# A change to a kernel

A Trainium2 kernel in raw Bass. Each change is traced through the code before it is run; then its result is given, and at the end why.

## The inputs

From the reference program:

~~~python
kernel_name = 'mk_gnn_ffn_d2_gnn_r16_5e4a3f'
~~~

The reference program's inputs, by name, type and shape:

~~~text
x: float32 [3125, 256]
src: int32 [53125]
dst: int32 [53125]
L0_gnn_Wl0: float32 [256, 512]
L0_gnn_bl0: float32 [512]
L0_gnn_Wr0: float32 [256, 512]
L0_gnn_gamma0: float32 [512]
L0_gnn_beta0: float32 [512]
L0_gnn_Wl1: float32 [512, 512]
L0_gnn_bl1: float32 [512]
L0_gnn_Wr1: float32 [512, 512]
L0_gnn_gamma1: float32 [512]
L0_gnn_beta1: float32 [512]
L0_gnn_Wl2: float32 [512, 256]
L0_gnn_bl2: float32 [256]
L0_gnn_Wr2: float32 [512, 256]
L0_gnn_gamma2: float32 [256]
L0_gnn_beta2: float32 [256]
L0_ffn_W_fx: float32 [256, 512]
L0_ffn_b_fx: float32 [512]
L0_ffn_W_x: float32 [256, 512]
L0_ffn_b_x: float32 [512]
L0_ffn_W_slice: float32 [64, 64]
L0_ffn_b_slice: float32 [64]
L0_ffn_W_q: float32 [64, 64]
L0_ffn_W_k: float32 [64, 64]
L0_ffn_W_v: float32 [64, 64]
L0_ffn_W_out: float32 [512, 256]
L0_ffn_b_out: float32 [256]
L0_ffn_temperature: float32 [1, 8, 1, 1]
L1_gnn_W1: float32 [256, 256]
L1_gnn_b1: float32 [256]
L1_gnn_W2: float32 [256, 256]
L1_gnn_b2: float32 [256]
L1_gnn_a: float32 [1]
L1_ffn_Wr: float32 [256, 8]
L1_ffn_br: float32 [8]
L1_ffn_ln_g: float32 [8, 256]
L1_ffn_ln_b: float32 [8, 256]
L1_ffn_W1: float32 [8, 256, 1024]
L1_ffn_b1: float32 [8, 1024]
L1_ffn_W2: float32 [8, 1024, 256]
L1_ffn_b2: float32 [8, 256]
~~~

## The kernel

This version passes the check below. Parts that the changes do not touch are left out, as marked.

~~~python
import concourse.bass as bass
from concourse import mybir
from contextlib import ExitStack, contextmanager
P = 128
N = 3125
EDGES = 53125
F = 256
HID = 512
T = -(-N // P)
TAIL = N - (T - 1) * P
BT = 5
NB = T // BT
BC = BT * P
TURNS = 3
XT = -(-TURNS * BT * BC // (2 * 256))
HB = BC // 2
EC = -(-EDGES // P)
GQ = 8
# ... lines 19 to 24 stand in the diff
LN_SCALE = 1024.0
BN_BOUND = 56.0
HEADS, DH, G = 8, 64, 64
EXPERTS, EH = 8, 1024
CAP = 256
CHUNKS = (2 * N + EXPERTS * (CAP - 1)) // CAP
SLOTS = CHUNKS * CAP
CT = CAP // P
SC = SLOTS // P
TR = 4 * P
EK = EH // P
EV = EK + 4
fp32, fp16, i32, u32 = mybir.dt.float32, mybir.dt.float16, mybir.dt.int32, mybir.dt.uint32
ALU, ACT, AX = mybir.AluOpType, mybir.ActivationFunctionType, mybir.AxisListType
class Order:
    def __init__(self, eng, sem):
        self.eng, self.sem, self.base, self.n, self.turn, self.per = eng, sem, 0, 0, None, 0
    def mark(self, ins):
        ins.then_inc(self.sem, 1)
        self.n += 1
    def settle(self):
        if self.turn is None:
            self.eng.wait_ge(self.sem, self.base + self.n)
        else:
            self.eng.wait_ge(self.sem, self.turn * self.per + (self.base + self.n))
    @contextmanager
    def loop(self, count, per):
        self.base, self.n = self.base + self.n, 0
        with self.eng.Fori(0, count) as i:
# ... lines 54 to 58 left out
    def loop_from(self, first, end, per):
        self.base, self.n = self.base + self.n - first * per, 0
        with self.eng.Fori(first, end) as i:
# ... lines 62 to 64 left out
        self.base, self.n, self.turn = self.base + end * per, 0, None
def build(nc, x, src, dst, w, out):
    ctx = ExitStack()
    with ctx:
        def sb(name, shape, dt=fp32):
            return ctx.enter_context(nc.sbuf_tensor(name, shape, dt))
        def sem(name):
            return ctx.enter_context(nc.semaphore(name))
        def dram(name, shape, dt):
            return nc.dram_tensor(name, shape, dt, kind="Internal").ap()
# ... lines 75 to 82 stand in the diff
        x_sum = dram("x_sum", (T * P + TR, F), fp32)
        evec_rows = dram("expert_vectors", (EXPERTS, P, EV), fp32)
        ring = sb("ring", [P, 8192])
        harena = sb("harena", [P, 12864])
        tarena = sb("tarena", [P, 4 * T * P + 2 * T])
        xrows = sb("xrows", [P, T, F])
        wl = sb("wl", [P, 2048])
        wr = sb("wr", [P, 2048])
        feat = sb("feat", [P, 4, BC])
        late = sb("late", [P, T * P])
# ... lines 93 to 97 left out
        ident16 = sb("ident16", [P, P], fp16)
        ones = sb("ones", [P, P])
        ones16 = sb("ones16", [P, P], fp16)
# ... lines 101 to 109 left out
        vec = [sb(f"vec{l}", [P, 3, 4]) for l in range(3)]
# ... lines 111 to 114 left out
        chunk = [ring[:, :].bitcast(fp16)[:, q * BT * BC:(q + 1) * BT * BC].rearrange("p (s c) -> p s c", s=BT)
                 for q in range(NB)]
        chunk_flat = [ring[:, :].bitcast(fp16)[:, q * BT * BC:(q + 1) * BT * BC] for q in range(NB)]
        h16 = harena[:, :].bitcast(fp16)
        def halves(d):
            return (runs(h16[:, 0:T * d], a=T), runs(h16[:, T * d:2 * T * d], a=T))
        tfeat = tarena[:, 0:4 * T * P].rearrange("p (f n) -> p f n", f=4)
        zeros16 = tarena[:, :].bitcast(fp16)[:, 0:AROW]
        deginv = late[:, :]
        ps = ctx.enter_context(nc.psum_tensor("ps", [P, 8, 512], fp32))
        ps16 = ps[:, :, :].bitcast(fp16)
        turned_rows16 = xrows[:, :, :].rearrange("p t c -> p (t c)").bitcast(fp16)
        turned = [runs(turned_rows16[:, s * BT * BC:(s + 1) * BT * BC], a=BT) for s in range(TURNS)]
        eint = harena[:, 6432:6432 + 3 * EC].bitcast(i32).rearrange("p (a c) -> p a c", a=3)
        eflt = harena[:, 7680:7680 + 4 * EC].rearrange("p (a c) -> p a c", a=4)
        keyT = harena[0:EC // GQ, 9344:9344 + GE]
        ekey = ring[:, 0:EC]
        espare = ring[:, EC:2 * EC]
        eweight = ring[:, 832:832 + 2 * GE - P]
        weight_ps = ps[:, 4:8, :].rearrange("p k c -> p (k c)")[:, 0:2 * GE - P]
        krow = ring[:, 2752:2752 + LOOK * GE].rearrange("p (a c) -> p a c", a=LOOK)
        ejunk = [late[:, q * GE // 2:(q + 1) * GE // 2].bitcast(fp16) for q in range(6)] + [
            ring[:, 6848 + q * GE // 2:6848 + (q + 1) * GE // 2].bitcast(fp16) for q in range(GQ - 6)]
        ecount = ring[:, 7872:7872 + 4 * GQ].rearrange("p (a c) -> p a c", a=4)
        eshift = ring[:, 7904:7904 + 4 * GQ].rearrange("p (a c) -> p a c", a=4)
        eidx = ring[:, 7936:7936 + 4 * GQ].bitcast(i32).rearrange("p (a c) -> p a c", a=4)
        evalue = ring[:, 7968:7968 + 4 * GQ].bitcast(fp16)[:, 0:4 * GQ].rearrange("p (a c) -> p a c", a=4)
        etrash_i = ring[:, 8000:8000 + GQ].bitcast(i32)
        etrash = ring[:, 8008:8008 + GQ]
# ... lines 144 to 156 left out
        stage_rows = runs(harena[:, 6432:6432 + T * F], a=T)
# ... lines 158 to 180 left out
        zrows, negrows = (runs(harena[:, T * (F + 2) // 2 + k * BT * F:T * (F + 2) // 2 + (k + 1) * BT * F], a=BT) for k in range(2))
        urows = runs(harena[:, 0:BT * F], a=BT)
        conv_halves = []
        for k in range(2):
            c0 = k * T * (2 * F + 2)
            conv_halves.append((runs(h16[:, c0:c0 + T * (F + 2)], a=T), runs(h16[:, c0 + T * (F + 2):c0 + T * (2 * F + 2)], a=T)))
# ... lines 187 to 193 left out
        xn = runs(tarena[:, T * F:2 * T * F], a=T)
        hot_lane = runs(tarena[:, 0:2 * T * P], a=2 * T)
# ... lines 196 to 199 left out
        xin = [runs(harena[:, 4096 + s * CT * F:4096 + (s + 1) * CT * F], a=CT) for s in range(2)]
        xeT = [runs(harena[:, 5120 + s * 2 * CAP:5120 + (s + 1) * 2 * CAP], a=2) for s in range(2)]
        yrow = [runs(harena[:, 6170 + s * CT * F:6170 + (s + 1) * CT * F], a=CT) for s in range(2)]
# ... lines 203 to 219 left out
        past = harena[:, 9920:9921]
        slot_node, slot_gate = (harena[:, 10464 + k * SC:10464 + (k + 1) * SC] for k in range(2))
        slot_pad = harena[:, 10464 + 2 * SC:10464 + 3 * SC]
        from_row, to_row = (harena[:, 10464 + k * SC:10464 + (k + 1) * SC].bitcast(i32) for k in (3, 4))
        const_i = harena[:, 10784:10784 + P].bitcast(i32)
        node_i = harena[:, 10912:10912 + T].bitcast(i32)
        trash_i = harena[:, 10944:10944 + SC].bitcast(i32)
        total, ends, starts = (harena[:, 9928 + k * EXPERTS:9928 + (k + 1) * EXPERTS] for k in range(3))
        chunks_i = harena[:, 9960:9960 + EXPERTS].bitcast(i32)
# ... lines 229 to 240 stand in the diff
        dve_order, pool_order = sem("dve_order"), sem("pool_order")
        ln_var, ln_std, bn_done = map(sem, ("ln_var", "ln_std", "bn_done"))
        sc_col, sc_row, sc_pow, sc_all, sc_ready = map(sem, ("scale_columns", "scale_across", "scale_power", "scale_spread", "scale_ready"))
        ad_turned = [sem(f"ad_turned{s}") for s in range(TURNS)]
        ad_out = [sem(f"ad_stored{s}") for s in range(TURNS)]
        def fresh(tag, *names):
            return [sem(f"{tag}_{n}") for n in names]
        ent = [fresh(f"in{l}", "rows", "hi", "lo", "tps", "tcopied", "rps", "rdone") for l in range(3)] + [fresh("in3", "rows", "lo", "tps")]
        agg = [fresh(f"agg{l}", "mean", "ops", "odone") for l in range(3)]
        deg, degdone = fresh("agg0", "deg", "degdone")
        first_summed = sem("first_features_summed")
        late_w = sem("late_weights_in")
# ... lines 253 to 261 left out
        row_in = [sem(f"chunk_rows_in{s}") for s in range(2)]
        e_in = [sem(f"chunk_vectors_in{s}") for s in range(2)]
        w1_in = [sem(f"expert_W1_in{s}") for s in range(2)]
        w2e_in = [sem(f"expert_W2_in{s}") for s in range(2)]
# ... lines 266 to 268 left out
        def nodes(b):
            return bass.ds(b * BC, BC)
# ... lines 271 to 296 left out
        DIMS = [(2, 4), (4, 4), (4, 2)]
        PASSES = [1, 2, 1]
        FIRST = [0, NB, 3 * NB, 4 * NB]
        @block.sync
        def _(sp):
            sp.wait_ge(filled, 2)
            cut = (P - 1) * EC
            for a, e in ((0, src), (1, dst)):
                for p0, p1 in ((0, 112), (112, P - 1)):
                    sp.dma_start(eint[p0:p1, a, :], e[p0 * EC:p1 * EC].rearrange("(p c) -> p c", c=EC)).then_inc(edges_in, 16)
# ... lines 307 to 313 stand in the diff
                sp.dma_start(krow[:, s, :], key_rows[s * GE:(s + 1) * GE].partition_broadcast(P)).then_inc(krow_in[s], 16)
            with sp.Fori(0, NG // LOOK - 1) as i:
# ... lines 316 to 327 stand in the diff
            for s in range(TURNS):
                sp.wait_ge(ad_out[s], 16 * len(range(s, NB * NB, TURNS)))
            sp.dma_start(xrows[:, 0:XT, :], x[0:XT * P, :].rearrange("(t p) d -> p t d", p=P)).then_inc(x_in, 16)
            for c in range(4):
                with sp.Fori(0, NB) as b:
                    load_chunks(at if c % 2 == 0 else ad, b, b + (FIRST[3] + c * NB + 1))
            for q in range(NB):
                sp.wait_ge(chunk_used[q], FIRST[3] + 4 * NB + 1)
            sp.wait_ge(r_act, 2)
            for k0, k1, c0 in ((0, EK, 0), (EK, EK + 2, 64), (EK + 2, EV, 80)):
                sp.dma_start(evec_rows[:, :, k0:k1].rearrange("e p k -> p e k"),
                             evec[:, c0:c0 + EXPERTS * (k1 - k0)].rearrange("p (e k) -> p e k", e=EXPERTS), allow_slow_non_contiguous=True).then_inc(moe_stored, 16)
# ... lines 340 to 354 left out
            with sp.Fori(1, CHUNKS // 2) as g:
# ... lines 356 to 363 left out
            for b in range(NB):
                r = slice(b * BC, min((b + 1) * BC, N))
# ... lines 366 to 368 left out
        def _(pool):
            o = Order(pool, pool_order)
            nc.gpsimd.memset(eint[:, 0:2, :], T * P - 1).then_inc(filled, 1)
            nc.gpsimd.memset(xrows[:, T - 1, :], 0.0).then_inc(filled, 1)
            for q in range(NB):
                pool.sem_inc(chunk_used[q], 1)
# ... lines 375 to 377 left out
            o.mark(nc.gpsimd.memset(eweight, float(GE + 1)))
# ... lines 379 to 383 left out
            o.mark(nc.gpsimd.iota(etrash_i, pattern=[[P, GQ]], base=ASIZE, channel_multiplier=1))
# ... lines 385 to 387 left out
            o.mark(nc.gpsimd.affine_select(out=tri[:, :], in_=tri[:, :], compare_op=ALU.is_gt, fill=0.0, base=0,
                                           pattern=[[1, P]], channel_multiplier=-1))
            o.mark(nc.gpsimd.affine_select(out=rowmask[:, T - 1:T], in_=rowmask[:, T - 1:T], compare_op=ALU.is_gt, fill=0.0,
                                           base=TAIL, pattern=[[0, 1]], channel_multiplier=-1))
            o.mark(nc.gpsimd.tensor_copy(lane[:, :], const_i))
            o.mark(nc.gpsimd.tensor_copy(node_no[:, :], node_i))
            o.mark(nc.gpsimd.tensor_copy(trash_row[:, :], trash_i))
            o.mark(nc.gpsimd.affine_select(out=eweight, in_=eweight, compare_op=ALU.is_gt, fill=1.0, base=GE - P,
                                           pattern=[[-1, 2 * GE - P]], channel_multiplier=1))
# ... lines 397 to 411 stand in the diff
            pool.dma_start(wl2, w["L0_gnn_Wl1"].rearrange("(d p) f -> p d f", p=P)).then_inc(wl1_in, 16)
            pool.wait_ge(ent[1][5], NB * 8 + 1)
            pool.dma_start(wr3, w["L0_gnn_Wr2"].rearrange("(d p) f -> p d f", p=P)).then_inc(w2_in, 16)
            pool.dma_start(wl3, w["L0_gnn_Wl2"].rearrange("(d p) f -> p d f", p=P)).then_inc(w2_in, 16)
            pool.wait_ge(chunk_used[NB - 1], FIRST[3] + 1)
            pool.wait_ge(agg[2][0], 2 * NB + 2)
            pool.dma_start(wout, w["L0_ffn_W_out"].rearrange("(h c) o -> c h o", c=DH)).then_inc(late_w, 16)
            pool.dma_start(wfx, w["L0_ffn_W_fx"].rearrange("(d p) f -> p d f", p=P)).then_inc(late_w, 16)
            for k, name in enumerate("qkv"):
# ... lines 421 to 433 left out
            with pool.Fori(0, NB) as b:
# ... lines 435 to 443 left out
            with pool.Fori(0, NB) as b:
# ... lines 445 to 450 left out
            pool.sem_inc(y_used, 2)
            def gather_rows(c):
                for i in range(CT):
                    j = c * CT + i
                    nc.gpsimd.indirect_dma_start(out=xin[c % 2][:, i, :], out_offset=None, in_=xn_rows,
                                                 in_offset=bass.IndirectOffsetOnAxis(ap=from_row[:, j:j + 1], axis=0)).then_inc(row_in[c % 2], 16)
# ... lines 457 to 462 left out
            for c in range(CHUNKS):
# ... lines 464 to 467 left out
                for i in range(CT):
                    j = c * CT + i
                    nc.gpsimd.indirect_dma_start(out=x_sum, out_offset=bass.IndirectOffsetOnAxis(ap=to_row[:, j:j + 1], axis=0),
                                                 in_=yrow[c % 2][:, i, :], in_offset=None, compute_op=ALU.add).then_inc(y_added, 16)
                pool.wait_ge(y_added, 16 * CT * (c + 1))
                pool.sem_inc(y_used, 1)
        @block.scalar
        def _(act):
            def wait(s, value):
                act.wait_ge(s, value)
                if not isinstance(value, int):
                    act.nop(nofuse=True)
            for l in range(3):
                act.sem_inc(ent[l][1], 1)
                act.sem_inc(ent[l][4], 1)
# ... lines 483 to 489 stand in the diff
            act.dma_start(wsl, w["L0_ffn_W_slice"]).then_inc(fold_in, 16)
            act.dma_start(bxT, w["L0_ffn_b_x"].rearrange("(h c) -> c h", c=DH), allow_slow_non_contiguous=True).then_inc(fold_in, 16)
            act.dma_start(temp_row, w["L0_ffn_temperature"].rearrange("a h b c -> a (h b c)")).then_inc(fold_in, 16)
            act.dma_start(bsl_row, w["L0_ffn_b_slice"].rearrange("(a g) -> a g", a=1)).then_inc(fold_in, 16)
            act.wait_ge(zero_ready, 1)
# ... lines 495 to 500 stand in the diff
            def bn_sqrt(k, n):
                wait(ln_var, k)
                nc.scalar.activation(bn_k[:, 1, 0:n], bn_k[:, 0, 0:n], ACT.Sqrt).then_inc(ln_std, 1)
            def products_done(b, fo):
                rps, rdone = ent[0][5:7]
                wait(rps, b * 4 + (fo + 2))
                k = 2 * (fo % 2)
                nc.scalar.activation(two(tfeat[:, fo, nodes(b)]), ps[:, k:k + 2, 0:HB],
                                     ACT.Identity, bias=vec[0][:, 0, fo:fo + 1]).then_inc(rdone, 1)
            def half_nodes(b, h):
                return bass.ds(b * BC + h * HB, HB)
            def half_relu(l, b, h):
                nfo = DIMS[l][1]
                if not isinstance(b, int) or b > 0:
                    wait(ent[l][5], (b - 1) * (2 * nfo) + ((h + 1) * nfo + 1))
                for f in range(4):
                    nc.scalar.activation(feat[:, f, h * HB:(h + 1) * HB], tfeat[:, f, half_nodes(b, h)], ACT.Relu,
                                         bias=bn_k[:, 3, f:f + 1], scale=bn_k[:, 0, f:f + 1]).then_inc(ent[l][0], 1)
            def half_done(l, b, h):
                nfo = DIMS[l][1]
                rps, rdone = ent[l][5:7]
                for fo in range(nfo):
                    n = h * nfo + fo
                    wait(rps, b * (2 * nfo) + (n + 2))
# ... lines 525 to 532 stand in the diff
            with act.Fori(0, NB) as b:
                for i in range(BT):
                    wait(rows, b * BT + (i + 1))
                    nc.scalar.activation(hh[:, bass.ds(b * BT + i, 1), :], urow[:, i:i + 1, :], ACT.Copy, scale=LN_SCALE).then_inc(hi, 1)
                wait(tps, b + 2)
                wait(rps, b * 4 + 1)
# ... lines 539 to 544 stand in the diff
                wait(ad_turned[s], 16 * BT * (n // TURNS + 1))
                act.dma_start(ad[:, sb_, db * BT * BC:(db + 1) * BT * BC], turned[s].rearrange("p i c -> p (i c)")).then_inc(ad_out[s], 16)
            def turn_adjacency(first, end):
                for n in range(first, end):
                    sb_, db, s = n // NB, n % NB, n % TURNS
                    if n >= TURNS:
                        wait(ad_out[s], 16 * (n // TURNS))
                    for j in range(BT):
                        t = sb_ * BT + j
                        act.dma_start_transpose(turned[s][:, :, j * P:(j + 1) * P], at[:, db, t * BC:(t + 1) * BC]).then_inc(ad_turned[s], 16)
# ... lines 555 to 558 left out
            for l in (1, 2):
                rows, hi, lo, tps, tcopied, rps, rdone = ent[l]
                nfo = DIMS[l][1]
                hh, _ = halves(HID)
                wait(bn_done, l)
                wait(sc_ready, l)
                def high_rows(b, tiles):
                    for i in tiles:
                        wait(tps, b * BT + (i + 2))
# ... lines 568 to 583 left out
                with act.Fori(1, NB - 1) as b:
# ... lines 585 to 589 left out
                if l == 1:
                    wait(c_sum, 1)
                    nc.scalar.activation(w3norm, ps[:, 7, 200:201], ACT.Sqrt, scale=float(HID)).then_inc(c_norm, 1)
            rows, lo, tps = ent[3]
            wait(bn_done, 3)
            with act.Fori(0, NB) as b:
                wait(tps, b * BT + 1)
# ... lines 597 to 599 left out
            act.sem_inc(f_tcp, 1)
            act.sem_inc(f_swc, 2)
            for s in (conv[2], r_tcp, e_gelu):
                act.sem_inc(s, 1)
            ln_sqrt(5)
            def transposed_copy(b, i, tps, tcp, bank, columns, base=0):
                wait(tps, b * BT + (base + BT + i + 1))
                nc.scalar.activation(columns, ps[:, bank, 0:F].rearrange("p (f c) -> p f c", f=2), ACT.Copy).then_inc(tcp, 1)
            def f_copy(t, i):
                wait(f_tps, t + 1)
                nc.scalar.activation(feat[:, 0:2, i * P:(i + 1) * P], ps[:, 7, 0:F].rearrange("p (f c) -> p f c", f=2), ACT.Copy).then_inc(f_tcp, 1)
            def f_exps(t, i):
                wait(f_sub, t + 2)
                nc.scalar.activation(logit[:, i % 3, :], logit[:, i % 3, :], ACT.Exp).then_inc(f_exp, 1)
            def f_weights(t, i):
                wait(f_used, t + (BT + 1))
                nc.scalar.activation(tfeat[:, :, bass.ds(t * P, P)], ps[:, 2 + i % 2, :].rearrange("p (k c) -> p k c", k=4), ACT.Copy).then_inc(f_swc, 1)
            three_stages(act.Fori(1, NB), f_copy, f_exps, f_weights)
            wait(f_dve, 7)
            nc.scalar.activation(att, att, ACT.Exp, scale=DH ** -0.5).then_inc(f_act, 1)
            wait(f_swc, T + 2)
            with act.Fori(0, NB) as b:
                for i in range(BT):
                    wait(f_rps, b * BT + (i + 1))
                    nc.scalar.activation(feat[:, :, i * P:(i + 1) * P], tfeat[:, :, bass.ds(b * BC + i * P, P)], ACT.Copy).then_inc(f_slot, 1)
            ln_sqrt(6)
            wait(c_sum, 2)
            nc.scalar.activation(wnorm, ps[:, 7, 200:202], ACT.Sqrt, scale=float(F)).then_inc(c_norm, 1)
            def conv_rows(k):
                _, tps, tcp, xps, hi, _ = conv
                def copy(t, i):
                    wait(tps, t + (k * T + BT + 1))
                    nc.scalar.activation(feat[:, 0:2, i * P:(i + 1) * P], ps[:, i % 2, 0:F].rearrange("p (f c) -> p f c", f=2), ACT.Copy).then_inc(tcp, 1)
                def high(t, i):
                    wait(xps, t + (k * T + 1))
                    nc.scalar.activation(conv_halves[0][0][:, bass.ds(t, 1), 0:F], ps[:, 2 + i % 2, 0:F].unsqueeze(1), ACT.Copy, scale=sc[:, 0:1]).then_inc(hi, 1)
                wait(sc_ready, 3 + k)
                three_stages(act.Fori(1, NB), copy, high, nothing)
            for c in range(4):
                if c == 0:
                    wait(c_ones, 2)
                if c % 2 == 0:
                    conv_rows(c // 2)
                    with act.Fori(0, NB) as b:
                        for i in range(BT):
                            wait(c_deg, b * BT + (c // 2 * T + i + 1))
                            nc.scalar.activation(conv_halves[1][0][:, bass.ds(b * BT + i, 1), 0:F], ps[:, i, 0:F].unsqueeze(1),
                                                 ACT.Copy, scale=rdeg[:, i:i + 1]).then_inc(c_hi, 1)
            with act.Fori(0, NB) as b:
                blk = bass.ds(b * BT, BT)
                for k in range(2):
                    wait(ln_var, b * 2 + (7 + k))
# ... lines 652 to 654 left out
                wait(e_xn, b * BT + BT)
                act.dma_start(xn_rows[bass.ds(b * BC, BC), :].rearrange("(t p) d -> p t d", p=P), xn[:, blk, :]).then_inc(xn_stored, 16)
            wait(r_dve, 1)
            nc.scalar.activation(gate2, gate2, ACT.Exp).then_inc(r_act, 1)
            wait(r_pe, 1)
            nc.scalar.activation(evec, ps[:, 6, 0:96], ACT.Copy).then_inc(r_act, 1)
            with act.Fori(0, CHUNKS // 2) as g:
                for s in range(2):
                    for k in range(EK):
                        wait(e_hps, g * (2 * EK) + (s * EK + k + 1))
                        nc.scalar.activation(hT[s][:, k, :], ps[:, k % 4, 0:CAP], ACT.Gelu, bias=evc[s][:, k:k + 1]).then_inc(e_gelu, 1)
        @block.vector
        def _(dve):
            o = Order(dve, dve_order)
            V = nc.vector
            V.memset(zeros16, 0.0).then_inc(zero_ready, 1)
            for s in (ent[0][2], ent[1][2], ent[2][2], ent[3][1], degdone):
                dve.sem_inc(s, 1)
            for l in range(3):
                dve.sem_inc(agg[l][0], 2)
                dve.sem_inc(agg[l][2], 1)
            def step(ins):
                o.mark(ins)
                o.settle()
            dve.wait_ge(edges_in, 16 * 6)
            step(V.tensor_scalar(eint[:, 2, :], eint[:, 0, :], 7, None, ALU.arith_shift_right))
            o.mark(V.tensor_copy(eflt[:, 0:3, :], eint[:, 0:3, :]))
            o.settle()
            step(V.tensor_scalar(eflt[:, 3, :], eflt[:, 1, :], float(BC), None, ALU.is_ge))
            for k in range(2, NB):
                step(V.scalar_tensor_tensor(out=eflt[:, 3, :], in0=eflt[:, 1, :], scalar=float(k * BC), in1=eflt[:, 3, :], op0=ALU.is_ge, op1=ALU.add))
# ... lines 686 to 707 stand in the diff
            for d in range(2):
                V.tensor_tensor(wxs[:, d, :].rearrange("p (h g) -> p h g", h=HEADS), ps[:, 5 + d, :].rearrange("p (h g) -> p h g", h=HEADS),
                                rtemp.unsqueeze(2).to_broadcast([P, HEADS, G]), ALU.mult).then_inc(fold_dve, 1)
            o.settle()
            o.mark(V.tensor_tensor(slice_bias[:, :].rearrange("p (h g) -> p h g", h=HEADS), bias_raw.rearrange("p (h g) -> p h g", h=HEADS),
                                   rtemp[0:1, :].unsqueeze(2).to_broadcast([1, HEADS, G]), ALU.mult))
            dve.wait_ge(fold_dve, 5)
            step(V.tensor_copy(weight_ps, eweight))
            def norm_variance(tiles):
# ... lines 717 to 730 left out
            def layernorm_stats(k):
                o.settle()
                norm_variance(slice(0, T))
# ... lines 734 to 744 left out
                dve.wait_ge(sc_all, k)
                step(V.tensor_scalar(sc[:, 1:2], ps[:, 7, P:P + 1], 2.0 ** -13, None, ALU.mult))
                V.reciprocal(sc[:, 0:1], sc[:, 1:2]).then_inc(sc_ready, 1)
            def bn_bound(l):
                o.mark(V.scalar_tensor_tensor(out=amax[:, 0:4], in0=vec[l][:, 1, :], scalar=-1.0, in1=vec[l][:, 1, :], op0=ALU.mult, op1=ALU.max))
                o.mark(V.scalar_tensor_tensor(out=amax[:, 4:8], in0=vec[l][:, 2, :], scalar=-1.0, in1=vec[l][:, 2, :], op0=ALU.mult, op1=ALU.max))
                o.settle()
                step(V.scalar_tensor_tensor(out=amax[:, 0:4], in0=amax[:, 0:4], scalar=BN_BOUND, in1=amax[:, 4:8], op0=ALU.mult, op1=ALU.add))
            def edges_of(i, first):
# ... lines 754 to 760 stand in the diff
                        ins = V.scalar_tensor_tensor(out=ejunk[q], in0=krow[:, s, :], scalar=key1, in1=weight_ps[:, GE - P - q * P:2 * GE - P - q * P],
                                                     op0=ALU.is_equal, op1=ALU.mult, accum_out=ecount[:, s, q:q + 1])
                    ins.then_inc(compared, 1)
                    four = slice(g * GQ, g * GQ + GQ) if first else bass.ds(i * (LOOK * GQ) + s * GQ, GQ)
                    dve.wait_ge(compared, (s + 1) if first else i * LOOK + (s + 1))
                    step(V.scalar_tensor_tensor(out=eshift[:, s, :], in0=ecount[:, s, :], scalar=float(GE + 1), in1=espare[:, four], op0=ALU.is_ge, op1=ALU.mult))
                    o.mark(V.tensor_scalar(evalue[:, s, :], ecount[:, s, :], float(GE), None, ALU.min))
                    V.tensor_tensor(eidx[:, s, :], eshift[:, s, :], ekey[:, four], ALU.add).then_inc(idx_ready, 1)
            dve.wait_ge(x_in, 32)
# ... lines 770 to 776 left out
            with o.loop_from(1, NB + 1, 2 * LOOK) as i:
# ... lines 778 to 788 left out
            with o.loop_from(NB + 1, NG // LOOK, 2 * LOOK) as i:
                edges_of(i, False)
            for l in range(3):
                nfi, nfo = DIMS[l]
# ... lines 793 to 797 left out
                def aggregated(b, width):
# ... lines 799 to 807 left out
                    for k in range(np_):
                        for j in range(2):
                            if j == 0:
                                dve.wait_ge(first_summed, b * np_ + (FIRST[l] + k + 1))
                            else:
                                dve.wait_ge(chunk_used[NB - 1], b * np_ + (FIRST[l] + k + 2))
# ... lines 814 to 823 left out
                    for fo in range(nfo):
                        dve.wait_ge(odone, b * nfo + (fo + 2))
                        for h in range(2):
                            c = HB if h == 0 else width
                            o.mark(V.bn_stats(bn_st[:, fo, bass.ds(b * 2 + h, 1), :].rearrange("p a s -> p (a s)"),
                                              tfeat[:, fo, bass.ds(b * BC + h * HB, c)]))
                with o.loop(NB - 1, 2 * nfo + (1 if l == 0 else 0)) as b:
                    aggregated(b, HB)
                aggregated(NB - 1, N - (NB - 1) * BC - HB)
# ... lines 833 to 844 left out
                step(V.tensor_tensor(bn_k[:, 0, 0:nfo], bn_k[:, 2, 0:nfo], vec[l][:, 1, 0:nfo], ALU.mult))
                step(V.tensor_tensor(bn_k[:, 1, 0:nfo], bn_mv[:, 0:nfo, 0], bn_k[:, 0, 0:nfo], ALU.mult))
                V.tensor_tensor(bn_k[:, 3, 0:nfo], vec[l][:, 2, 0:nfo], bn_k[:, 1, 0:nfo], ALU.subtract).then_inc(bn_done, 1)
                if l == 0:
# ... lines 849 to 853 left out
                    with dve.Fori(0, NB) as b:
# ... lines 855 to 859 left out
                elif l == 1:
# ... lines 861 to 867 left out
                    with dve.Fori(0, NB) as b:
# ... lines 869 to 873 left out
                else:
                    rows, lo, tps = ent[3]
                    dve.wait_ge(x_in, 48)
# ... lines 877 to 885 left out
            dve.sem_inc(f_sub, 1)
            dve.sem_inc(f_x, 1)
            dve.sem_inc(c_read, BT)
            dve.sem_inc(conv[5], 1)
            dve.sem_inc(r_lgc, 1)
            dve.sem_inc(e_y, 2)
            dve.wait_ge(ent[3][1], T + 1)
            dve.wait_ge(chunk_used[NB - 1], FIRST[3] + 1)
# ... lines 894 to 928 left out
            for k, part in enumerate((qT, kT, vS)):
                V.tensor_copy(part, ps[0:DH, 1 + k, :]).then_inc(f_dve, 1)
# ... lines 931 to 944 left out
            for k in range(2):
                half = slice(k * DH, (k + 1) * DH)
# ... lines 947 to 978 left out
            def edge_degree(b, c, i):
                if i < BT - 1:
                    dve.wait_ge(c_bank, b * (BT - 1) + (c * NB * (BT - 1) + i + 1))
                else:
                    dve.wait_ge(chunk_used[NB - 1], b + (FIRST[3] + c * NB + 2))
# ... lines 984 to 994 left out
            three_stages(dve.Fori(1, NB), conv_normal, nothing, conv_low(0))
            for c in range(4):
                if c == 2:
# ... lines 998 to 1001 left out
                    three_stages(dve.Fori(1, NB), nothing, nothing, conv_low(1))
# ... lines 1003 to 1147 left out
            with dve.Fori(0, CHUNKS // 2 - 1) as g:
# ... lines 1149 to 1152 left out
            expert_rows(CHUNKS - 1, CHUNKS // 2 * 16, 1)
            chunk_out(CHUNKS - 2, 0)
            chunk_out(CHUNKS - 1, 1)
        @block.tensor
        def _(pe):
            M = nc.tensor.matmul
            pe.sem_inc(ent[3][2], 1)
            for l in range(3):
                pe.sem_inc(ent[l][3], 1)
                pe.sem_inc(ent[l][5], 1)
# ... lines 1163 to 1174 stand in the diff
                    ins = nc.tensor.transpose(ps[0:DH, 1 + n // 4, (n % 4) * P:(n % 4 + 1) * P], wx_in[:, d, h * DH:(h + 1) * DH], ident[:, :])
            ins.then_inc(fold_pe, 1)
            pe.wait_ge(fold_dve, 1)
            M(ps[:, 7, 0:HEADS], ones[0:1, :], rtemp[0:1, :], start=True, stop=True).then_inc(fold_pe, 1)
            pe.wait_ge(fold_dve, 3)
            for d in range(2):
                for h in range(HEADS):
                    M(ps[:, 5 + d, h * G:(h + 1) * G], wxT[:, h, d * P:(d + 1) * P], wsl, start=True, stop=True)
            for h in range(HEADS):
                ins = M(ps[0:1, 7, h * G:(h + 1) * G], bxT[:, h:h + 1], wsl, start=True, stop=True)
            ins.then_inc(fold_pe, 1)
# ... lines 1186 to 1194 left out
            def half_products(l, b, h, weights):
                nfo = DIMS[l][1]
# ... lines 1197 to 1200 left out
                    for d in range(4):
                        ins = M(ps[:, 4 + n % 4, 0:HB], weights[:, d, fo * P:(fo + 1) * P], feat[:, d, h * HB:(h + 1) * HB], start=(d == 0), stop=(d == 3))
                    ins.then_inc(rps, 1)
            def enter_block(l, b, tile_rows, weights):
                rows, _, lo = ent[l][0:3]
                for h, tiles in ((0, (0, 1)), (1, (2, 3, 4))):
                    pe.wait_ge(rows, b * 8 + (4 * h + 4))
                    for i in tiles:
                        pe.wait_ge(lo, b * BT + (2 if i == 4 else 1))
# ... lines 1210 to 1216 stand in the diff
                pe.wait_ge(ent[0][6], b * 4 + 1)
                for i in range(BT):
                    for f in range(2):
                        c = i * P
                        ins = nc.tensor.transpose(ps[:, 2 * f + c // 512, c % 512:c % 512 + P], urow[:, i, f * P:(f + 1) * P], ident[:, :])
                ins.then_inc(tps, 1)
                pe.wait_ge(tcopied, b + 2)
                products(b)
            def aggregate(l, b, k, width, at_rows=None):
                n = b * PASSES[l] + (FIRST[l] + k)
                hh, hl = halves(width)
# ... lines 1228 to 1234 stand in the diff
                        if l == 0 and f == 0:
                            if t == 0:
                                pe.wait_ge(degdone, b + 1)
                            if s == 0:
                                for j in range(BT):
                                    for h in range(2):
                                        ins = M(ps[:, 4 + h, 0:HB], ones16[:, :], chunk[q][:, j, h * HB:(h + 1) * HB],
                                                start=(t + j == 0), stop=(t + j == T - 1))
                                if q == NB - 1:
# ... lines 1244 to 1246 left out
                        for part in (hh, hl):
                            for h in range(2):
                                ins = M(ps[:, 2 * f + h, 0:HB], part[:, t, (2 * k + f) * P:(2 * k + f + 1) * P], chunk[q][:, s, h * HB:(h + 1) * HB],
                                        start=(t == 0 and part is hh), stop=(t == T - 1 and part is hl))
                        if t == T - 1 and f == 0:
                            ins.then_inc(first_summed, 1)
                    ins.then_inc(chunk_used[q], 1)
# ... lines 1254 to 1262 left out
                        for d in range(nfi):
                            ins = M(ps[:, k + h, 0:HB], wl2[:, d, fo * P:(fo + 1) * P], feat[:, d, h * HB:(h + 1) * HB],
                                    start=(d == 0), stop=(d == nfi - 1))
                    ins.then_inc(ops, 1)
            def half_scale(k):
                pe.wait_ge(sc_col, k)
                M(ps[0:1, 7, 0:P], sc[:, 2:3], ident[:, :], start=True, stop=True).then_inc(sc_row, 1)
                pe.wait_ge(sc_pow, k)
                M(ps[:, 7, P:P + 1], ones[0:1, :], sc1[:, 2:3], start=True, stop=True).then_inc(sc_all, 1)
# ... lines 1272 to 1278 stand in the diff
            pe.wait_ge(agg[0][2], NB * 4 + 1)
            half_scale(1)
            rows, hi, lo, tps, tcopied, rps, rdone = ent[1]
            pe.wait_ge(wr1_in, 16)
            pe.wait_ge(sc_ready, 1)
            def turned_rows(i):
                for f in range(4):
                    ins = nc.tensor.transpose(ps[:, i % 4, f * P:(f + 1) * P], feat[:, f, i * P:(i + 1) * P], ident[:, :])
                ins.then_inc(ent[1][3], 1)
            with pe.Fori(0, NB) as b:
# ... lines 1289 to 1292 left out
            with pe.Fori(0, NB) as b:
# ... lines 1294 to 1307 left out
            with pe.Fori(0, NB) as b:
# ... lines 1309 to 1311 left out
            with pe.Fori(0, NB) as b:
# ... lines 1313 to 1315 left out
            with pe.Fori(0, NB) as b:
# ... lines 1317 to 1322 left out
            pe.sem_inc(f_used, BT)
            pe.sem_inc(f_rps, BT)
            pe.sem_inc(conv[1], BT)
            pe.sem_inc(r_tps, BT)
            pe.sem_inc(e_yps, 2)
# ... lines 1328 to 1352 left out
            three_stages(pe.Fori(1, NB), f_turn, f_logits, f_tokens)
# ... lines 1354 to 1357 left out
            def head(h):
                return slice(h * G, (h + 1) * G)
# ... lines 1360 to 1391 left out
            with pe.Fori(0, NB) as b:
# ... lines 1393 to 1404 left out
            def conv_rows(k):
# ... lines 1406 to 1418 left out
                three_stages(pe.Fori(1, NB), turn, product, nothing)
# ... lines 1420 to 1422 left out
            def conv_sums(b, c):
                hh, hl = conv_halves[c % 2]
                for q in range(NB):
                    pe.wait_ge(chunk_in[q], b * 16 + 16 * (FIRST[3] + c * NB + 1))
# ... lines 1427 to 1436 left out
                    ins.then_inc(chunk_used[q], 1)
            for c in range(4):
# ... lines 1439 to 1442 left out
                if c < 3:
                    with pe.Fori(0, NB) as b:
# ... lines 1445 to 1465 left out
            with pe.Fori(1, NB) as b:
# ... lines 1467 to 1504 left out
            with pe.Fori(0, CHUNKS // 2 - 1) as g:
# ... lines 1506 to 1532 left out
~~~

## The check

Each version is built for the chip and then run in the instruction-level simulator with its race detector on. The run must end, and the outputs must be finite and agree with the reference within bounds. A version can fail by a data race, a semaphore race, a deadlock, NaN or inf, wrong values, a read of memory that it has not written, or a refusal by the build. The simulator fills memory that was never written with NaN and refuses most reads of bytes that still belong to an earlier tile.

## Change 1, to the kernel above

~~~diff
--- before.py
+++ after.py
@@ -19,6 +19,7 @@
 GE = GQ * P
 NG = EC // GQ
 LOOK = 4
+GROUP = GQ * 16
 AROW = T * BC
 ASIZE = NB * P * AROW
 EPS = 1e-5
@@ -75,8 +76,10 @@
         def runs(ap, **k):
             return ap.rearrange("p (a b) -> p a b", **k)
         at_flat = dram("at_counts", (ASIZE + GE, 1), fp16)
+        odd_flat = dram("odd_counts", (ASIZE + GE, 1), fp16)
         ad_flat = dram("ad_counts", (ASIZE, 1), fp16)
         at = at_flat[0:ASIZE, :].rearrange("(b p r) a -> p b (r a)", b=NB, p=P)
+        odd = odd_flat[0:ASIZE, :].rearrange("(b p r) a -> p b (r a)", b=NB, p=P)
         ad = ad_flat.rearrange("(b p r) a -> p b (r a)", b=NB, p=P)
         key_rows = dram("key_rows", (EC * P,), fp32)
         xn_rows = dram("xn_rows", (T * P, F), fp32)
@@ -229,12 +232,13 @@
         chunk_no_i = harena[0:1, 9968:9968 + CHUNKS].bitcast(i32)
         chunk_no, chunk_of = harena[0:1, 10000:10000 + CHUNKS], harena[0:1, 10032:10032 + CHUNKS]
         passed = harena[0:1, 10064:10064 + CHUNKS * EXPERTS].rearrange("p (c e) -> p c e", c=CHUNKS)
-        consts_ready, filled, edges_in, x_in, zero_ready, zeroed, vec_in = map(sem, (
-            "consts_ready", "filled", "edges_in", "x_in", "zero_ready", "zeroed", "vec_in"))
+        consts_ready, filled, edges_in, x_in, zero_ready, zeroed = map(sem, (
+            "consts_ready", "filled", "edges_in", "x_in", "zero_ready", "zeroed"))
         fold_in, fold_pe, fold_dve = map(sem, ("fold_in", "fold_pe", "fold_dve"))
-        keyT_psum, keyT_ready, key_ready, key_stored = map(sem, ("keyT_psum", "keyT_ready", "key_ready", "key_stored"))
+        keys_dve, key_stored = map(sem, ("keys_dve", "key_stored"))
         krow_in = [sem(f"krow_in{s}") for s in range(LOOK)]
-        compared, idx_ready, scattered = map(sem, ("compared", "idx_ready", "scattered"))
+        compared, idx_ready, even_added, odd_added, groups_landed = map(sem, ("compared", "idx_ready", "even_groups_added", "odd_groups_added", "groups_landed"))
+        sum_out = [sem(f"sums_stored{k}") for k in range(2)]
         chunk_in = [sem(f"chunk_in{q}") for q in range(NB)]
         chunk_used = [sem(f"chunk_used{q}") for q in range(NB)]
         w0_in, wr1_in, wl1_in, w2_in = map(sem, ("first_weights_in", "wr1_in", "wl1_in", "w2_in"))
@@ -307,7 +311,7 @@
                 sp.dma_start(eint[P - 1:P, a, 0:EDGES - cut], e[cut:EDGES].rearrange("(p c) -> p c", p=1)).then_inc(edges_in, 16)
             sp.dma_start(xrows[:, 0:T - 1, :], x[0:(T - 1) * P, :].rearrange("(t p) d -> p t d", p=P)).then_inc(x_in, 16)
             sp.dma_start(xrows[0:TAIL, T - 1, :], x[(T - 1) * P:N, :]).then_inc(x_in, 16)
-            sp.wait_ge(keyT_ready, 1)
+            sp.wait_ge(keys_dve, 2)
             sp.dma_start(key_rows.rearrange("(q r n) -> r q n", q=GQ, n=P), keyT.rearrange("r (q n) -> r q n", q=GQ)).then_inc(key_stored, 16)
             sp.wait_ge(key_stored, 16)
             for s in range(LOOK):
@@ -316,12 +320,22 @@
                 for s in range(LOOK):
                     sp.wait_ge(compared, LOOK * i + (s + 1))
                     sp.dma_start(krow[:, s, :], key_rows[bass.ds(i * (LOOK * GE) + (s + LOOK) * GE, GE)].partition_broadcast(P)).then_inc(krow_in[s], 16)
-            sp.wait_ge(scattered, NG * GQ * 16)
+            sp.wait_ge(even_added, (NG + LOOK) // 2 * GROUP)
+            sp.wait_ge(odd_added, (NG - LOOK) // 2 * GROUP)
             def load_chunks(table, b, done):
                 for q in range(NB):
                     sp.wait_ge(chunk_used[q], done)
                     sp.dma_start(chunk_flat[q], table[:, bass.ds(b, 1), q * BT * BC:(q + 1) * BT * BC].rearrange("p o e -> p (o e)")).then_inc(chunk_in[q], 16)
-            for l in range(3):
+            for n in range(NB * NB):
+                b, q = n // NB, n % NB
+                part = slice(q * BT * BC, (q + 1) * BT * BC)
+                sp.wait_ge(chunk_used[q], b + 1)
+                if n >= NB:
+                    sp.wait_ge(sum_out[(n - NB) % 2], 16 * ((n - NB) // 2 + 1))
+                sp.dma_start(chunk_flat[q], at[:, b, part]).then_inc(chunk_in[q], 16)
+            for k in range(2):
+                sp.wait_ge(sum_out[k], 16 * len(range(k, NB * NB, 2)))
+            for l in range(1, 3):
                 with sp.Fori(0, NB) as b:
                     for k in range(PASSES[l]):
                         load_chunks(at, b, b * PASSES[l] + (FIRST[l] + k + 1))
@@ -397,15 +411,40 @@
             o.settle()
             nc.gpsimd.tensor_copy(ident16[:, :], ident[:, :]).then_inc(consts_ready, 1)
             pool.wait_ge(zeroed, 16 * (NB + 1))
-            with pool.Fori(0, NG // LOOK) as i:
+            def add_group(s, table, added):
+                for q in range(GQ):
+                    nc.gpsimd.indirect_dma_start(
+                        out=table, out_offset=bass.IndirectOffsetOnAxis(ap=eidx[:, s, q:q + 1], axis=0),
+                        in_=evalue[:, s, q:q + 1], in_offset=None, compute_op=ALU.add).then_inc(added, 16)
+            for s in range(LOOK):
+                pool.wait_ge(idx_ready, s + 1)
+                add_group(s, at_flat, even_added)
+                pool.wait_ge(even_added, (s + 1) * GROUP)
+                pool.sem_inc(groups_landed, 1)
+            pool.wait_ge(zeroed, 2 * 16 * (NB + 1))
+            for s in range(LOOK):
+                pool.wait_ge(idx_ready, LOOK + s + 1)
+                if s == 2:
+                    pool.wait_ge(even_added, (LOOK + 1) * GROUP)
+                    pool.sem_inc(groups_landed, 1)
+                if s == 3:
+                    pool.wait_ge(odd_added, GROUP)
+                    pool.sem_inc(groups_landed, 1)
+                add_group(s, at_flat if s % 2 == 0 else odd_flat, even_added if s % 2 == 0 else odd_added)
+            with pool.Fori(2, NG // LOOK) as i:
                 for s in range(LOOK):
                     pool.wait_ge(idx_ready, LOOK * i + (s + 1))
+                    if s % 2 == 0:
+                        pool.wait_ge(even_added, i * (LOOK // 2 * GROUP) + (2 + s // 2) * GROUP)
+                    else:
+                        pool.wait_ge(odd_added, i * (LOOK // 2 * GROUP) + (s // 2 - 2) * GROUP)
+                    pool.sem_inc(groups_landed, 1)
                     pool.nop(nofuse=True)
-                    for q in range(GQ):
-                        nc.gpsimd.indirect_dma_start(
-                            out=at_flat, out_offset=bass.IndirectOffsetOnAxis(ap=eidx[:, s, q:q + 1], axis=0),
-                            in_=evalue[:, s, q:q + 1], in_offset=None, compute_op=ALU.add).then_inc(scattered, 16)
-                    pool.wait_ge(scattered, i * (LOOK * GQ * 16) + (s + 1) * (GQ * 16))
+                    add_group(s, at_flat if s % 2 == 0 else odd_flat, even_added if s % 2 == 0 else odd_added)
+            for n in range(NB * NB):
+                b, q = n // NB, n % NB
+                pool.wait_ge(chunk_in[q], 32 * b + 16)
+                pool.dma_start(runs(chunk_flat[q], a=2), runs(odd[:, b, q * BT * BC:(q + 1) * BT * BC], a=2), accum_op=ALU.add).then_inc(chunk_in[q], 16)
             pool.wait_ge(ent[0][5], NB * 4 + 1)
             pool.dma_start(wr2, w["L0_gnn_Wr1"].rearrange("(d p) f -> p d f", p=P)).then_inc(wr1_in, 16)
             pool.wait_ge(agg[0][1], NB * 4 + 1)
@@ -483,7 +522,7 @@
                 act.sem_inc(ent[l][6], 1 if l == 0 else 4)
             for l in range(3):
                 for k, name in enumerate(("bl", "gamma", "beta")):
-                    act.dma_start(vec[l][:, k, 0:DIMS[l][1]], w[f"L0_gnn_{name}{l}"].rearrange("(f p) -> p f", p=P), allow_slow_non_contiguous=True).then_inc(vec_in, 16)
+                    act.dma_start(vec[l][:, k, 0:DIMS[l][1]], w[f"L0_gnn_{name}{l}"].rearrange("(f p) -> p f", p=P), allow_slow_non_contiguous=True).then_inc(w0_in, 16)
             act.dma_start(wr2[:, 0:2, :], w["L0_gnn_Wr0"].rearrange("(d p) f -> p d f", p=P)).then_inc(w0_in, 16)
             act.dma_start(wl2[:, 0:2, :], w["L0_gnn_Wl0"].rearrange("(d p) f -> p d f", p=P)).then_inc(w0_in, 16)
             act.dma_start(wx_in, w["L0_ffn_W_x"].rearrange("(d p) f -> p d f", p=P)).then_inc(fold_in, 16)
@@ -495,6 +534,10 @@
             for b in range(NB):
                 act.dma_start(at[:, b, :], zeros16).then_inc(zeroed, 16)
             act.dma_start(at_flat[ASIZE:ASIZE + GE, :].rearrange("(p n) a -> p (n a)", p=P), zeros16[:, 0:GE // P]).then_inc(zeroed, 16)
+            act.wait_ge(zeroed, 16 * (NB + 1))
+            for b in range(NB):
+                act.dma_start(odd[:, b, :], zeros16).then_inc(zeroed, 16)
+            act.dma_start(odd_flat[ASIZE:ASIZE + GE, :].rearrange("(p n) a -> p (n a)", p=P), zeros16[:, 0:GE // P]).then_inc(zeroed, 16)
             def ln_sqrt(k):
                 wait(ln_var, k)
                 nc.scalar.activation(ln_s[:, :], ln_r[:, :], ACT.Sqrt).then_inc(ln_std, 1)
@@ -525,8 +568,8 @@
                     nc.scalar.activation(tfeat[:, fo, half_nodes(b, h)], ps[:, 4 + n % 4, 0:HB],
                                          ACT.Identity, bias=vec[l][:, 0, fo:fo + 1]).then_inc(rdone, 1)
             ln_sqrt(1)
-            wait(vec_in, 16 * 9)
-            wait(zeroed, 16 * (NB + 1))
+            wait(w0_in, 16 * 11)
+            wait(zeroed, 2 * 16 * (NB + 1))
             wait(fold_dve, 5)
             rows, hi, lo, tps, tcopied, rps, rdone = ent[0]
             hh, _ = halves(F)
@@ -539,6 +582,14 @@
                 nc.scalar.activation(feat[:, 0:2, :], ps[:, 0:4, :].rearrange("p (f k) c -> p f (k c)", f=2)[:, :, 0:BC], ACT.Copy).then_inc(tcopied, 1)
                 for fo in range(4):
                     products_done(b, fo)
+            for n in range(NB * NB):
+                b, q = n // NB, n % NB
+                wait(chunk_in[q], 32 * b + 32)
+                if n >= 2:
+                    wait(sum_out[n % 2], 16 * (n // 2))
+                act.dma_start(at[:, b, q * BT * BC:(q + 1) * BT * BC], chunk_flat[q]).then_inc(sum_out[n % 2], 16)
+            for k in range(2):
+                wait(sum_out[k], 16 * len(range(k, NB * NB, 2)))
             bn_sqrt(2, 4)
             def store_turned(n):
                 sb_, db, s = n // NB, n % NB, n % TURNS
@@ -686,22 +737,22 @@
             step(V.tensor_scalar(ekey, eflt[:, 0, :], float(AROW), None, ALU.mult))
             step(V.scalar_tensor_tensor(out=ekey, in0=eflt[:, 2, :], scalar=float(BC - P * AROW), in1=ekey, op0=ALU.mult, op1=ALU.add))
             step(V.scalar_tensor_tensor(out=ekey, in0=eflt[:, 3, :], scalar=float(P * AROW - BC), in1=ekey, op0=ALU.mult, op1=ALU.add))
-            V.tensor_tensor(ekey, ekey, eflt[:, 1, :], ALU.add).then_inc(key_ready, 1)
-            dve.wait_ge(key_ready, 1)
+            V.tensor_tensor(ekey, ekey, eflt[:, 1, :], ALU.add).then_inc(keys_dve, 1)
+            dve.wait_ge(keys_dve, 1)
             dve.wait_ge(consts_ready, 1)
             step(V.tensor_copy(etrash, etrash_i))
             o.mark(V.tensor_tensor(espare.rearrange("p (g q) -> p g q", q=GQ), etrash.unsqueeze(1).to_broadcast([P, NG, GQ]),
                                    ekey.rearrange("p (g q) -> p g q", q=GQ), ALU.subtract))
-            dve.wait_ge(keyT_psum, 1)
-            V.tensor_copy(keyT, ps[0:EC // GQ, 0:GE // 512, :].rearrange("p k c -> p (k c)")).then_inc(keyT_ready, 1)
+            dve.wait_ge(fold_pe, 1)
+            V.tensor_copy(keyT, ps[0:EC // GQ, 0:GE // 512, :].rearrange("p k c -> p (k c)")).then_inc(keys_dve, 1)
             dve.wait_ge(fold_in, 16 * 5)
             step(V.tensor_scalar(temp_row, temp_row, 0.1, 5.0, ALU.max, ALU.min))
             V.reciprocal(rtemp[0:1, :], temp_row).then_inc(fold_dve, 1)
-            dve.wait_ge(fold_pe, 1)
+            dve.wait_ge(fold_pe, 2)
             V.tensor_copy(wxT.rearrange("p h d -> p (h d)"), ps[0:DH, 1:5, :].rearrange("p k c -> p (k c)")).then_inc(fold_dve, 1)
-            dve.wait_ge(fold_pe, 2)
+            dve.wait_ge(fold_pe, 3)
             V.tensor_copy(rtemp, ps[:, 7, 0:HEADS]).then_inc(fold_dve, 1)
-            dve.wait_ge(fold_pe, 3)
+            dve.wait_ge(fold_pe, 4)
             dve.wait_ge(fold_dve, 3)
             o.mark(V.tensor_tensor(bias_raw.rearrange("p (h g) -> p h g", h=HEADS), ps[0:1, 7, :].rearrange("p (h g) -> p h g", h=HEADS),
                                    bsl_row.unsqueeze(1).to_broadcast([1, HEADS, G]), ALU.add))
@@ -754,7 +805,7 @@
                 for s in range(LOOK):
                     dve.wait_ge(krow_in[s], 16 * (i + 1) if first else i * 16 + 16)
                     if not first:
-                        dve.wait_ge(scattered, i * (LOOK * GQ * 16) + (s + 1 - LOOK) * (GQ * 16))
+                        dve.wait_ge(groups_landed, LOOK * i + (s + 1 - LOOK))
                     g = i * LOOK + s
                     for q in range(GQ):
                         key1 = ekey[:, g * GQ + q:g * GQ + q + 1] if first else ekey[:, bass.ds(i * (LOOK * GQ) + s * GQ + q, 1)]
@@ -1163,12 +1214,12 @@
             for l in range(3):
                 pe.sem_inc(agg[l][1], 1)
             pe.wait_ge(consts_ready, 1)
-            pe.wait_ge(key_ready, 1)
+            pe.wait_ge(keys_dve, 1)
             for q in range(GQ):
                 ins = nc.tensor.transpose(ps[0:NG, q // 4, (q % 4) * P:(q % 4 + 1) * P], ekey[:, q * NG:(q + 1) * NG], ident[:, :])
-            ins.then_inc(keyT_psum, 1)
+            ins.then_inc(fold_pe, 1)
             pe.wait_ge(fold_in, 16 * 5)
-            pe.wait_ge(keyT_ready, 1)
+            pe.wait_ge(keys_dve, 2)
             for h in range(HEADS):
                 for d in range(2):
                     n = 2 * h + d
@@ -1210,7 +1261,7 @@
                         tile_rows(i)
                     half_products(l, b, h, weights)
             rows, hi, lo, tps, tcopied, rps, rdone = ent[0]
-            pe.wait_ge(w0_in, 32)
+            pe.wait_ge(w0_in, 16 * 11)
             pe.wait_ge(fold_dve, 5)
             with pe.Fori(0, NB) as b:
                 pe.wait_ge(rows, b * BT + BT)
@@ -1228,7 +1279,10 @@
                 if l == 0:
                     pe.wait_ge(agg[0][2], b * 4 + 1)
                 for q in range(NB):
-                    pe.wait_ge(chunk_in[q], n * 16 + 16)
+                    if l == 0:
+                        pe.wait_ge(chunk_in[q], b * 32 + 32)
+                    else:
+                        pe.wait_ge(chunk_in[q], n * 16 + 16 * (NB + 1))
                     order = [(s, f) for s in range(BT) for f in range(2)]
                     for s, f in (sorted(order, key=lambda sf: sf[1]) if q in (0, NB - 1) else order):
                         t = q * BT + s
@@ -1272,7 +1326,7 @@
             pe.wait_ge(ent[0][1], T + 1)
             pe.wait_ge(ent[0][2], T + 1)
             pe.wait_ge(ent[0][6], NB * 4 + 1)
-            pe.wait_ge(w0_in, 32)
+            pe.wait_ge(w0_in, 16 * 11)
             with pe.Fori(0, NB) as b:
                 aggregate(0, b, 0, F)
                 mean_products(0, b, 2, 4)
~~~

### Trace

1. Hunks in order.
   - GROUP = 8*16 = 128. LOOK stays 4, NG = 416/8 = 52.
   - A DRAM table `odd_flat` and its view `odd` [128, 5, 16000] are added.
   - Semaphores: `vec_in` goes into `w0_in`; `keyT_psum` into `fold_pe`; `key_ready` and `keyT_ready` into `keys_dve`; `scattered` splits into `even_added`, `odd_added` and `groups_landed`. `sum_out[0..1]` is new.
   - SP: key wait on `keys_dve`, waits on both add counts, a 25-step load of `at` for layer 0, and `range(1, 3)` for the other layers.
   - Pool: groups alternate between the tables, then 25 accumulating DMAs from `odd` into `chunk_flat`.
   - ACT: zeroes `odd`, waits on the merged counts, stores 25 summed chunks to `at`.
   - DVE: `keys_dve`, `fold_pe` values one higher, `groups_landed` before slot reuse.
   - PE: `keys_dve`, `fold_pe`, `w0_in` at 176, new `chunk_in` values in `aggregate`.

2. Merged key and fold semaphores. DVE raises `keys_dve` to 1 at the ekey add. PE waits for 1, transposes, and raises `fold_pe` to 1. DVE waits for that, copies keyT, and `keys_dve` becomes 2. SP and PE wait for 2. PE then raises `fold_pe` to 2, 3 and 4 for the wx transposes, the temperature matmul and the bias matmuls; DVE waits 2, 3, 4 match. Each semaphore has one incrementing engine here.

3. Merged weights. Nine `vec` loads plus Wr0 and Wl0 make 11 DMAs, so 176. ACT waits `16 * 11` and both PE waits use the same total. A wait on the full total cannot be met by a subset. Closed.

4. Zeroing. ACT issues 6 DMAs to `at` (96), waits 96, then 6 to `odd` (192). Pool's wait for 96 therefore counts only `at`, and pool waits 192 before any odd group. Does `zeros16` in `tarena` survive long enough? ACT writes `tfeat` only after `wait(zeroed, 2 * 16 * (NB + 1))`, which covers the added reads too.

5. Group counts, first trips. Groups 0..3 all go to `at`, each followed by `even_added` 128, 256, 384, 512 and a `groups_landed` increment up to 4. Group 4 is even and group 5 odd, both issued without a further wait on `even_added` or `odd_added`. Before group 6, `even_added` 640 shows group 4 landed, count 5. Before group 7, `odd_added` 128 shows group 5 landed, count 6.
   In the loop, i=2, s=0: even 512+256 = 768, groups 0-3, 4, 6; count 7. s=1: odd 512-256 = 256, groups 5, 7; count 8. s=2: even 896, including group 8. s=3: odd 384, including group 9. At i=12, s=3: odd 3072-128 = 2944 = 23 groups, right before the 24th. Totals are 28 even (3584) and 24 odd (3072), matching SP's waits.

6. Can two groups collide in one table? Each same-table predecessor has fully landed before the next is issued, so at most one group per table is in flight, and trash rows lie in separate tables. Slot reuse: DVE for group g waits `groups_landed` >= g-3, so groups 0..g-4 have landed, and g-4 was the last user of slot g%4. Pool reaches that count at group g-2 at the latest, needing only idx of group g-2, which DVE has produced. No cycle.

7. Layer 0 sums, n=0: SP loads `at` into chunk 0, `chunk_in[0]` = 16; pool waits 16 and adds, 32; ACT and PE wait 32. n=5: SP waits `chunk_used[0]` >= 2 and `sum_out[0]` >= 16, so PE and store 0 are done with the chunk. n=24: chunk 4 goes to 144 and then 160, and SP has waited `sum_out[1]` >= 160, store 19 being the tenth on that semaphore. ACT waits for store n-2 before issuing n, so each `sum_out` has one store in flight. Final counts 13 and 12 give 208 and 192, awaited by SP and ACT before later reads of `at`.

8. Operands of the accumulating DMA: both sides fp16, viewed [128, 2, 1600], issued from pool. The DMA page of the Trainium skill ties per-element accumulate to the GpSimd queue, and its 2048-element limit is respected. The load it adds onto has its full 16, as an accumulate needs. Legal.

9. Deadlock? For b=1 the chunks need PE's layer-0 aggregation. The printed lines of that work use DVE, and ACT's next step after its stores is `bn_sqrt(2, 4)`. Pool's later weight loads feed layer 1 and later work. No cycle appears.

10. Who else waits on `chunk_in`? Each of the five chunk semaphores now gets two increments of 16 per block in layer 0. Layer 0: 5*32 = 160. Layer 1: 10 loads, up to 320. Layer 2: 5 loads, up to 400. `aggregate` was moved: n=5 gives 80+96 = 176 = 160+16, and the last, n=19, gives 304+96 = 400. Those are right.

11. The remaining reader is `conv_sums`: `pe.wait_ge(chunk_in[q], b * 16 + 16 * (FIRST[3] + c * NB + 1))`, which no hunk touches. FIRST[3] = 20, so c=0, b=0 waits for 336. Before the change, 20 loads had given 320, and 336 meant the first convolution load. Now layer 2 already leaves 400, and that load brings 416. The wait is 80 too low.

12. Run it. c=0, b=0..4 waits 336, 352, 368, 384, 400: all met before SP issues any convolution load. c=1, b=0 waits 416, the value of the c=0, b=0 load. SP's `load_chunks` waits `chunk_used[q]` >= 21 + b + 5c, which only keeps a load after PE's previous reads. Nothing printed keeps PE's read after the load. Going from b=0 to b=1, PE finishes q=4 and reads chunk 0 while SP may still be writing it by DMA. Part of `conv_sums` and its callers is left out, but the printed wait is the one tied to these loads.

13. Consequence: chunk reads by matmul and chunk writes by the SP queue are unordered, with stale adjacency as a possible value. `chunk_used` would also run ahead, letting earlier loads start under reads that expected later ones. Wrong sums could follow, but the unordered pair is met first by the race detector.

14. Weighing: the group scheme, merged semaphores and layer-0 sum all close. The stale convolution wait does not, and it is too low on every schedule. The forecast is a data race on the ring chunks between SP's convolution loads and PE's `conv_sums`; wrong values rank second.

Verdict before the run: it fails with a data race (chance of passing: 4 in 100).

### Result

The version was refused by the build.

~~~text
AssertionError: dma_start(accum_op=add): each DMA descriptor would accumulate 3200 source elements, over the DGE compute engine's limit of 2048 (NEURON_ISA_TPB_DMA_MAX_CCE_ELEMENT); on TRN2 such a descriptor aborts, hangs or returns wrong sums. Pass max_dma_last_dim=4096 (bytes) or smaller to split the rows.
  line 1584, in kernel: build(nc, aps["x"], aps["src"], aps["dst"], weights, out)
  line 382, in build: @block.gpsimd
  line 447, in _: pool.dma_start(runs(chunk_flat[q], a=2), runs(odd[:, b, q * BT * BC:(q + 1) * BT * BC], a=2), accum_op=ALU.add).then_inc(chunk_in[q], 16)
~~~

## Trying a fix

The message refuses the pool's `accum_op=ALU.add` load: a descriptor would accumulate 3200 elements, limit 2048. BT*BC = 5*640 = 3200 fp16 elements, 6400 bytes per partition. `runs(..., a=2)` only views this as two adjacent runs of 1600; both sides stay contiguous, so the build counts one run of 3200. The change added this line. The repair must bound the descriptor itself: `max_dma_last_dim=3200` bytes is 1600 elements, exactly two per row, with the semaphore counts kept. The refusal hides the fault of step 11: layer 0 now raises each `chunk_in[q]` by 160, not 80, so 400 stand before the convolution, whose first load gives 416, while `conv_sums` waits for 336. Its wait needs 16*NB = 80 more; the other printed waits already match.

~~~diff
--- before.py
+++ after.py
@@ -445,5 +445,6 @@
                 b, q = n // NB, n % NB
                 pool.wait_ge(chunk_in[q], 32 * b + 16)
-                pool.dma_start(runs(chunk_flat[q], a=2), runs(odd[:, b, q * BT * BC:(q + 1) * BT * BC], a=2), accum_op=ALU.add).then_inc(chunk_in[q], 16)
+                pool.dma_start(runs(chunk_flat[q], a=2), runs(odd[:, b, q * BT * BC:(q + 1) * BT * BC], a=2), accum_op=ALU.add,
+                               max_dma_last_dim=3200).then_inc(chunk_in[q], 16)
             pool.wait_ge(ent[0][5], NB * 4 + 1)
             pool.dma_start(wr2, w["L0_gnn_Wr1"].rearrange("(d p) f -> p d f", p=P)).then_inc(wr1_in, 16)
@@ -1478,5 +1479,5 @@
                 hh, hl = conv_halves[c % 2]
                 for q in range(NB):
-                    pe.wait_ge(chunk_in[q], b * 16 + 16 * (FIRST[3] + c * NB + 1))
+                    pe.wait_ge(chunk_in[q], b * 16 + 16 * (FIRST[3] + (c + 1) * NB + 1))
                     order = [(s, i) for s in range(BT) for i in range(BT)]
                     for s, i in (sorted(order, key=lambda si: si[1]) if q in (0, NB - 1) else order):
~~~

Each descriptor now carries 1600 elements, under 2048, and 3200 bytes divides the 6400-byte row evenly. Destinations stay distinct and one increment of 16 remains. The convolution wait becomes 416 + 16*(b + 5*c), exactly the value after its own load, up to 720, so it neither passes early nor starves. The remaining risk is an ordering fault in left-out lines that the build refusal hid; the printed counts close, so passing is likely. Chance of passing: 79 in 100.

The patched version stopped with an error in the simulator.

~~~text
RuntimeError: Attempt to update semaphore #122 chunk_in0 in software dma but it must start at 0 and instead its value is 16
~~~

### A second try, on top of the first

The build refusal is gone; a fault it hid now shows, one that the first patch left in place. SP's load raises `chunk_in[0]`, the message's `chunk_in0`, to 16. Then the pool's accumulate, a software DMA, increments it for the first time at 16, and such a semaphore must start at 0. The change set this off by putting both DMAs on one semaphore; all five `chunk_in[q]` do so. The accumulates need a software-only semaphore. `odd_added` is one, started at 0 and standing at 24*128 = 3072 after the groups, so it costs no new semaphore. Accumulate n brings 3072 + 16*(n+1); the pool waits for the previous total first. `chunk_in` returns to one load per count: `n * 16 + 16`, and 336 in `conv_sums`, whose 80 extra must therefore go.

~~~diff
--- before.py
+++ after.py
@@ -444,7 +444,8 @@
             for n in range(NB * NB):
                 b, q = n // NB, n % NB
-                pool.wait_ge(chunk_in[q], 32 * b + 16)
+                pool.wait_ge(chunk_in[q], 16 * b + 16)
+                pool.wait_ge(odd_added, (NG - LOOK) // 2 * GROUP + 16 * n)
                 pool.dma_start(runs(chunk_flat[q], a=2), runs(odd[:, b, q * BT * BC:(q + 1) * BT * BC], a=2), accum_op=ALU.add,
-                               max_dma_last_dim=3200).then_inc(chunk_in[q], 16)
+                               max_dma_last_dim=3200).then_inc(odd_added, 16)
             pool.wait_ge(ent[0][5], NB * 4 + 1)
             pool.dma_start(wr2, w["L0_gnn_Wr1"].rearrange("(d p) f -> p d f", p=P)).then_inc(wr1_in, 16)
@@ -586,5 +587,5 @@
             for n in range(NB * NB):
                 b, q = n // NB, n % NB
-                wait(chunk_in[q], 32 * b + 32)
+                wait(odd_added, (NG - LOOK) // 2 * GROUP + 16 * (n + 1))
                 if n >= 2:
                     wait(sum_out[n % 2], 16 * (n // 2))
@@ -1281,8 +1282,7 @@
                     pe.wait_ge(agg[0][2], b * 4 + 1)
                 for q in range(NB):
+                    pe.wait_ge(chunk_in[q], n * 16 + 16)
                     if l == 0:
-                        pe.wait_ge(chunk_in[q], b * 32 + 32)
-                    else:
-                        pe.wait_ge(chunk_in[q], n * 16 + 16 * (NB + 1))
+                        pe.wait_ge(odd_added, b * (16 * NB) + ((NG - LOOK) // 2 * GROUP + 16 * (q + 1)))
                     order = [(s, f) for s in range(BT) for f in range(2)]
                     for s, f in (sorted(order, key=lambda sf: sf[1]) if q in (0, NB - 1) else order):
@@ -1479,5 +1479,5 @@
                 hh, hl = conv_halves[c % 2]
                 for q in range(NB):
-                    pe.wait_ge(chunk_in[q], b * 16 + 16 * (FIRST[3] + (c + 1) * NB + 1))
+                    pe.wait_ge(chunk_in[q], b * 16 + 16 * (FIRST[3] + c * NB + 1))
                     order = [(s, i) for s in range(BT) for i in range(BT)]
                     for s, i in (sorted(order, key=lambda si: si[1]) if q in (0, NB - 1) else order):
~~~

SP alone now raises `chunk_in`, and only the pool's software DMAs raise `odd_added`, which ends at 3072 + 400 = 3472. One accumulate is in flight at a time, so each ACT and PE total names its own chunk, and SP's wait for 3072 precedes the first load. The pool's added waits concern only its own earlier DMAs, so they close no cycle. What remains is the mixing of indirect and plain software DMAs on one semaphore, and faults in left-out lines. Chance of passing: 80 in 100.

The patched version passed the check.

The run confirms that the refusal and the semaphore error are both gone; the patched version was not run on a chip. The patch cures both. It gives up overlap: accumulates of different chunks could be in flight together, and now run one at a time. Alternating between two software-only semaphores would allow two in flight. The `runs(..., a=2)` views were kept. The `conv_sums` race of the trace was never run.

## Why change 1 failed

The limit of 2048 comes from the message, and the DMA page of the Trainium skill also gives it as trn2's maximum for the collective-compute unit. Runs that are adjacent on both sides count as one row unless a bound splits them; the joining is what the message's count shows, not a printed line. Before the change no line accumulated whole chunks: the indirect DMAs into `at_flat` added one element per partition and index.

The second rule comes from the simulator's message. The same page says, for a chip, to dedicate one semaphore to a DMA, which must be 0 at the first DMA use. The first DMA on `chunk_in[0]` was SP's load, which found it at 0; the check applied the rule to the first software DMA, which found it at 16. Before the change `chunk_in[q]` had no software DMA on it, and `scattered` was raised by the pool's software DMAs alone. In the patched version `odd_added` has that property.

The trace in hindsight. Step 8 went wrong. It took the view "[128, 2, 1600]" as the descriptor shape and wrote that the "2048-element limit is respected". The right limit was in hand but was compared with 1600, though the line carried no argument that bounds a descriptor.

Step 7 counted `chunk_in[0]` correctly, at 16 after SP's load and 32 after the pool's accumulate, but did not ask whether a software DMA may join a semaphore that already stands at 16. Step 14 repeats both errors when it says that the layer-0 sum closes.

Steps 10 to 12 recount correctly: 400 on `chunk_in` before the convolution, against a first `conv_sums` wait of 336. That race was never met, since the failing version was not built. In the patched version layer 0 adds only 16 per load, 20 loads give 320, and 336 is then the first convolution load. The forecast of a data race fails, because a refusal by the build comes before any race can be detected.

To carry over. When an accumulating DMA is kept under the 2048-element limit by reshaping its operands, check whether the split dims are contiguous on both sides; if they are, count the joined row unless an explicit bound such as `max_dma_last_dim` splits it. Then check that its semaphore stands at 0 when the first software DMA uses it.
